# Causal multi-query attention, cross-attention and routed expert feed-forward on two sequences

A Trainium2 kernel in raw Bass, and a series of changes to it. Each change is traced through the code, then its result is given.

`plan_side` lays out one global list of positions: two idle slots, sixteen tile slots holding the 288 attention steps, and three idle slots. Positions also carry side stages for the same and neighbouring tiles, such as projections, transposes, cross-attention and norms. `pe`, `dve`, `act` and `pool` all walk this list, taking the side stages 0, 2, 3 and 3 positions late. Scores rotate through three `S` banks, value sums through two `O` banks, and side jobs through three `W` banks, with `side_ready`, `act_freed`, `dve_freed`, `ot_ready` and similar semaphores ordering producer and consumer. After the walk, rows are routed to experts, scattered to sorted order in DRAM, passed through the expert feed-forward and stored to their original places.

## The inputs

The reference program's inputs, by name, type and shape:

~~~text
x: float32 [2, 1024, 256]
ctx_1024: float32 [2, 77, 256]
L0_attn_g1: float32 [256]
L0_attn_Wq: float32 [1024, 256]
L0_attn_Wkv: float32 [128, 256]
L0_attn_Wout: float32 [256, 1024]
L0_attn_g2: float32 [256]
L0_xattn_W_q: float32 [256, 256]
L0_xattn_b_q: float32 [256]
L0_xattn_W_k: float32 [256, 256]
L0_xattn_b_k: float32 [256]
L0_xattn_W_v: float32 [256, 256]
L0_xattn_b_v: float32 [256]
L0_xattn_W_out: float32 [256, 256]
L0_xattn_b_out: float32 [256]
L0_ffn_w_router: float32 [256, 4]
L0_ffn_w_v: float32 [4, 256, 2048]
L0_ffn_w_proj: float32 [4, 1024, 256]
~~~

## The kernel

This version passes the check below. Parts that the changes do not touch are left out, as marked.

~~~python
from contextlib import ExitStack
import concourse.bass as bass
from concourse import mybir
F32 = mybir.dt.float32
F32R = mybir.dt.float32r
I32 = mybir.dt.int32
ACT = mybir.ActivationFunctionType
ALU = mybir.AluOpType
AX = mybir.AxisListType
P = 128
BATCH, SEQ, DIM = 2, 1024, 256
TOKENS = BATCH * SEQ
TILES = TOKENS // P
TPB = SEQ // P
CH = DIM // P
HEADS, DH = 16, 64
GROUPS = 4
HPG = HEADS // GROUPS
QKV = HEADS * DH + 2 * DH
NQ = 3
QB = QKV // NQ
HPB = QB // DH
CTX, CPAD = 77, 80
XH, XD = 16, 16
HK = XH * CPAD
HKC = HK // P
SB = 4 * CPAD
EXP, HID = 4, 1024
SORTED = TOKENS // P + EXP - 1
ROW = DIM + 1
EPS = 1e-5
SIM_SCALE = 16.0
NEG = -1e30
RING = 4
KV = TPB + 2
XS = 4
WB = 3
STAGES = [
    ("xattn_out", 0, -3, 0.00), ("heads_out", 3, -1, 0.02), ("z2_turn", 0, -2, 0.04),
    ("q_turn", 0, 1, 0.06), ("q_turn", 1, 1, 0.09), ("out_turn", 0, -1, 0.12), ("out_turn", 1, -1, 0.14),
    ("x2_logits", 0, -3, 0.15), ("q_turn", 2, 1, 0.17), ("norm_x", 0, 2, 0.19),
    ("q_turn", 3, 1, 0.21), ("q_turn", 4, 1, 0.23),
    ("heads_out", 0, 0, 0.26), ("out_proj", 0, -1, 0.27), ("z_turn", 0, 2, 0.30),
    ("scores", 0, -2, 0.33), ("scores", 1, -2, 0.37), ("xa_norm", 0, -1, 0.39),
    ("scores", 2, -2, 0.41), ("scores", 3, -2, 0.45),
    ("qkv", 0, 2, 0.48), ("x1_stats", 0, -1, 0.50), ("heads_out", 1, 0, 0.51), ("qkv", 1, 2, 0.53),
    ("probs_exp", 0, -2, 0.55), ("qkv", 2, 2, 0.57), ("z2_norm", 0, -1, 0.59), ("qkv_squares", 0, 2, 0.61),
    ("probs_sum", 0, -2, 0.63), ("qkv_sums", 0, 2, 0.66), ("probs_norm", 0, -2, 0.69),
    ("heads_out", 2, 0, 0.76), ("q_norm", 0, 2, 0.80), ("probs_turn", 0, -2, 0.83),
    ("q_high", 0, 2, 0.86), ("probs_turn", 1, -2, 0.88), ("q_low", 0, 2, 0.92), ("probs_turn", 2, -2, 0.94),
]
READER = {
    "z_turn": ["act"], "qkv": ["act"] * 3, "q_turn": ["act", "dve", "act", "dve", "act"],
    "heads_out": ["dve"] * 4, "out_turn": ["act"] * 2, "out_proj": ["dve"], "z2_turn": ["act"],
    "scores": ["dve"] * 4, "probs_turn": ["act", "dve", "act"], "xattn_out": ["dve"],
}
LN = 4
AHEAD = 3
LATER = {"pe": 0, "dve": 2, "act": 3, "pool": 3}
IDLE_POSITIONS = 8
MIN_POSITIONS = 4
FIRST_SLOT, LAST_SLOT = -2, TILES - 1 + 3
def plan_steps():
    steps, start = [], []
    for t in range(TILES):
        for g in range(GROUPS):
            start.append(len(steps))
            steps += [(t, g, j) for j in range(t % TPB + 1)]
    start.append(len(steps))
    return steps, start
def plan_side(start, freed):
    positions, side = [], []
    counts = {e: sum(1 for q, _ in freed if q == e) for e in ("act", "dve")}
    for slot in range(FIRST_SLOT, LAST_SLOT + 1):
        if 0 <= slot < TILES:
            own = range(start[GROUPS * slot], start[GROUPS * (slot + 1)])
            ks = []
            for n, k in enumerate(own):
                ks += [k] + [None] * (max(len(own), MIN_POSITIONS) * (n + 1) // len(own) - len(ks) - 1)
        else:
            ks = [None] * IDLE_POSITIONS
        here = [[] for _ in ks]
        for name, part, shift, at in sorted(STAGES, key=lambda s: s[3]):
            t = slot + shift
            if not 0 <= t < TILES:
                continue
            job = None
            if name in READER:
                e = READER[name][part]
                counts[e] += 1
                job = len(freed)
                freed.append((e, counts[e]))
            here[int(at * len(ks))].append((name, part, t, job))
        positions += ks
        side += here
    return positions, side
def build(nc, x, wqkv_t, wout_t, g1, g2, ctx_t, xwq, xwk_t, xwv_t, xwout_t, biases, xbout,
          wr_t, w_v, w_proj, out):
    steps, group_start = plan_steps()
    N_STEPS = len(steps)
    setup = [("kv", m) for m in range(4)]
    for b in range(BATCH):
        setup += [("g", b, c, n) for c in range(CH) for n in range(4)]
        setup += [("bias", b, n) for n in range(4)]
        setup += [("v", b, n) for n in range(HKC)]
    freed = []
    for s in setup:
        e = "dve" if s[0] == "kv" else "act"
        freed.append((e, 1 + sum(1 for q, _ in freed if q == e)))
    positions, side = plan_side(group_start, freed)
    group_end = {group_start[n + 1] - 1: n for n in range(len(group_start) - 1)}
    job_of = {(name, part, t): job for here in side for name, part, t, job in here}
    N_SIDE = len(freed)
    x_rows = x.rearrange("(t p) d -> p t d", p=P)
    with ExitStack() as keep:
        def sem(name):
            return keep.enter_context(nc.semaphore(name))
        def sb(ctx, name, shape, dt=F32):
            return ctx.enter_context(nc.sbuf_tensor(name, shape, dt))
# ... lines 120 to 143 left out
        G = [sb(early, f"G{b}", [P, CH, HK]) for b in range(BATCH)]
        BI = [sb(early, f"BI{b}", [P, HK], F32R) for b in range(BATCH)]
        VP = [sb(early, f"VP{b}", [P, HKC, DIM]) for b in range(BATCH)]
# ... lines 147 to 234 left out
        S = [keep.enter_context(nc.psum_tensor(f"S{n}", [P, 512], F32)) for n in range(AHEAD)]
        O = [keep.enter_context(nc.psum_tensor(f"O{n}", [P, 512], F32)) for n in range(2)]
        W = [keep.enter_context(nc.psum_tensor(f"W{n}", [P, 512], F32)) for n in range(WB)]
        HT = [W[2], S[2]]
        sorted_rows = nc.dram_tensor("sorted_rows", [SORTED * P, ROW], F32, kind="Internal").ap()
# ... lines 240 to 324 left out
        def freed_wait(eng, job):
            if job >= WB:
                who, n = freed[job - WB]
                eng.wait_ge(act_freed if who == "act" else dve_freed, n)
        def store(pool, n):
            pool.wait_ge(res_ready, n + 1)
            pool.indirect_dma_start(out=out, out_offset=bass.IndirectOffsetOnAxis(
                ap=xs[:, n % XS, DIM:ROW].bitcast(I32), axis=0), in_=res[:, n % 2, :], in_offset=None,
                bounds_check=TOKENS - 1, oob_is_err=False).then_inc(stored[n % 2], 16)
        def program(engine):
            for n in range(len(positions) + LATER[engine]):
                k = positions[n] if n < len(positions) else None
                m = n - LATER[engine]
                yield k, side[m] if m >= 0 else []
        def freed_count(name, part, t):
            return freed[job_of[name, part, t]][1]
        def job_count(name, part, t):
            return job_of[name, part, t] + 1
        @block.sync
        def _(sp):
            for b in range(BATCH):
                sp.dma_start(xall[:, b * TPB:(b + 1) * TPB, 0:DIM], x_rows[:, b * TPB:(b + 1) * TPB, :])\
                    .then_inc(x_in[b], 16)
            sp.dma_start(wk[:], xwk_t.rearrange("(c p) n -> p c n", p=P)).then_inc(wk_in, 16)
            sp.dma_start(wv[:], xwv_t.rearrange("(c p) n -> p c n", p=P)).then_inc(wk_in, 16)
            sp.dma_start(ctxs[:], ctx_t.rearrange("(c p) n -> p c n", p=P)).then_inc(wk_in, 16)
            sp.dma_start(bcol[:], biases).then_inc(wk_in, 16)
            sp.dma_start(wq2[:], xwq.rearrange("(c p) n -> p c n", p=P)).then_inc(wk_in, 16)
            sp.dma_start(wo2[:], xwout_t.rearrange("(c p) n -> p c n", p=P)).then_inc(wk_in, 16)
            sp.dma_start(wout[:], wout_t.rearrange("(c p) n -> p c n", p=P)).then_inc(wo_in, 16)
            sp.wait_ge(consts, 14)
            for n in range(SORTED):
                sp.dma_start(sorted_rows[n * P:(n + 1) * P, :], pad_row[:]).then_inc(pad_out, 16)
            sp.wait_ge(logit_ready, TILES)
            sp.wait_ge(act_done, 1)
            sp.wait_ge(pe_done, 1)
            for n in range(EXP * CH):
                e, c = n // CH, n % CH
                if n >= 2:
                    sp.wait_ge(wlo_ready, n - 1)
                sp.dma_start(raw[:, n % 2, :], w_v[e, c * P:(c + 1) * P, :]).then_inc(raw_in[n % 2], 16)
                if c == 0:
                    sp.dma_start(wps[:, e], w_proj[e].rearrange("(c p) n -> p c n", p=P)).then_inc(ffn_w, 16)
            sp.wait_ge(scattered, 16 * TILES)
            for n in range(SORTED):
                if n >= XS:
                    sp.wait_ge(stored[(n - XS) % 2], 16 * ((n - XS) // 2 + 1))
                sp.dma_start(xs[:, n % XS, :], sorted_rows[n * P:(n + 1) * P, :]).then_inc(xs_in[n % XS], 16)
        @block.gpsimd
        def _(pool):
            nc.gpsimd.memset(ident[:], 0.0).then_inc(consts, 1)
            nc.gpsimd.memset(tri[:], 1.0).then_inc(consts, 1)
            nc.gpsimd.memset(own[:], 1.0).then_inc(consts, 1)
            nc.gpsimd.memset(rowm[:], 0.0).then_inc(consts, 1)
            nc.gpsimd.memset(half[:], -0.5).then_inc(consts, 1)
# ... lines 380 to 411 left out
            def root():
                nonlocal n_root
                n_root += 1
                pool.wait_ge(ln_step, n_root)
                if n_root > LN:
                    pool.wait_ge(ln_step, n_root)
                nc.gpsimd.tensor_tensor(rs2[:, n_root % LN, :], ri2[:, n_root % LN, :], half[:, 0:1], ALU.pow).then_inc(ln_root, 1)
            for k, stages in program("pool"):
# ... lines 420 to 424 left out
                for name, part, t, job in stages:
# ... lines 426 to 431 left out
                    elif name == "q_low":
                        pool.wait_ge(qhi_ready, t + 1)
                        pool.wait_ge(qlo_ready, t + 1)
                        if t >= KV:
                            pool.wait_ge(pv_done, group_start[GROUPS * TPB * ((t - KV) // TPB + 1)])
                        vs = t % KV
                        nc.gpsimd.tensor_copy(vhi[:, vs, 0:DH], qhl[:, HEADS + 1, 0, :].bitcast(F32)).then_inc(v_ready, 1)
# ... lines 439 to 441 left out
                    elif name == "xa_norm":
                        pool.wait_ge(xa_ready, t + 1)
                        nc.gpsimd.tensor_tensor(xa[:], xa[:], g2b[:], ALU.mult).then_inc(xa_step, 1)
                        pool.wait_ge(xa_step, t + 1)
                        nc.gpsimd.tensor_tensor(xall[:, t, 0:DIM], xall[:, t, 0:DIM], xa[:], ALU.add)\
                            .then_inc(x1_ready, 1)
                    elif name == "x1_stats":
                        root()
                    elif name == "z2_norm":
                        pool.wait_ge(z2_ready, t + 1)
                        nc.gpsimd.tensor_tensor(xall[:, t, 0:DIM], xall[:, t, 0:DIM], boutb[:], ALU.add)\
                            .then_inc(x1b_ready, 1)
                    elif name == "probs_norm":
                        pool.wait_ge(rsm_ready, t + 1)
                        nc.gpsimd.tensor_tensor(sc[:], sc[:], rsm[:].unsqueeze(2).broadcast_to([P, XH, CPAD]),
                                                ALU.mult).then_inc(pn_ready, 1)
                    elif name == "xattn_out":
                        root()
            pool.wait_ge(pad_out, 16 * SORTED)
            pool.wait_ge(x2_ready, TILES)
            pool.wait_ge(logit_ready, TILES)
            nc.gpsimd.iota(tnum_i[:], pattern=[[1, SORTED + 1]], base=0, channel_multiplier=0).then_inc(tile_num, 1)
            pool.wait_ge(pos_ready, 1)
            for t in range(TILES):
                pool.indirect_dma_start(out=sorted_rows, out_offset=bass.IndirectOffsetOnAxis(ap=pos_i[:, t:t + 1], axis=0),
                                        in_=xall[:, t, :], in_offset=None).then_inc(scattered, 16)
            for n in range(SORTED):
                pool.wait_ge(f_step, n + 1)
                nc.gpsimd.tensor_tensor(frs[:], fri[:], half[:, 0:1], ALU.pow).then_inc(f_root, 1)
                if n >= 2:
                    store(pool, n - 2)
            store(pool, SORTED - 2)
            store(pool, SORTED - 1)
            for n in range(2):
                pool.wait_ge(stored[n], 16 * ((SORTED - n + 1) // 2))
        @block.scalar
        def _(act):
            def carry_off(G_):
                act.wait_ge(pv_done, group_start[G_ + 1])
                if G_ >= 2:
                    act.wait_ge(rl_ready, G_ - 1)
                nc.scalar.copy(oT[0:DH + 1, G_ % 2, :], O[G_ % 2][0:DH + 1, :]).then_inc(ot_ready, 1)
            act.dma_start(wqkv[:], wqkv_t.rearrange("(c p) n -> p c n", p=P)).then_inc(w_in, 16)
            act.dma_start(g1c[:], g1).then_inc(w_in, 16)
            for job, s in enumerate(setup):
                if s[0] == "kv":
                    continue
                act.wait_ge(side_ready, job + 1)
                w = W[job % WB]
                if s[0] == "g":
                    _, b, c, n = s
                    nc.scalar.copy(G[b][:, c, n * SB:(n + 1) * SB], w[:, 0:SB]).then_inc(act_freed, 1)
                elif s[0] == "bias":
                    _, b, n = s
                    if b > 0 and n == 0:
                        act.wait_ge(bias_step, 5 * b)
                    nc.scalar.copy(braw[:, n * SB:(n + 1) * SB], w[:, 0:SB]).then_inc(act_freed, 1)
                else:
                    _, b, n = s
                    nc.scalar.copy(VP[b][:, n, :], w[:, 0:DIM]).then_inc(act_freed, 1)
            for n, (k, stages) in enumerate(program("act")):
                if k is not None:
                    act.wait_ge(s_ready, k + 1)
                    if k >= RING:
                        act.wait_ge(pl_ready, k - RING + 1)
                    nc.scalar.activation(pr[:, k % RING, :], S[k % AHEAD][:], ACT.Exp, scale=SIM_SCALE)\
                        .then_inc(p_ready, 1)
                if 0 <= n - AHEAD < len(positions) and positions[n - AHEAD] in group_end:
                    carry_off(group_end[positions[n - AHEAD]])
                for name, part, t, job in stages:
                    if name == "z_turn":
                        act.wait_ge(side_ready, job + 1)
                        if t >= 1:
                            act.wait_ge(side_ready, job_count("qkv", 2, t - 1))
                        nc.scalar.copy(zT[:].rearrange("p c n -> p (c n)"), W[job % WB][:, 0:DIM]).then_inc(act_freed, 1)
                    elif name == "qkv":
                        act.wait_ge(side_ready, job + 1)
                        if t >= 1 and part == 0:
                            act.wait_ge(qn_ready, t)
                            act.wait_ge(sq_ready, t)
                        nc.scalar.copy(qraw[:, part * QB:(part + 1) * QB], W[job % WB][:, 0:QB]).then_inc(act_freed, 1)
                    elif name == "qkv_squares":
                        act.wait_ge(act_freed, freed_count("qkv", 2, t))
                        if t >= 1:
                            act.wait_ge(ss_ready, t)
                        nc.scalar.activation(sq[:], qraw[:], ACT.Square).then_inc(sq_ready, 1)
                    elif name == "q_high":
                        act.wait_ge(qn_ready, t + 1)
                        if t >= 1:
                            act.wait_ge(side_ready, job_count("q_turn", 4, t - 1))
                            act.wait_ge(v_ready, 2 * t)
                            act.wait_ge(kdup_ready, 2 * t)
                        nc.scalar.copy(qhl[:, :, 0, :], qn[:]).then_inc(qhi_ready, 1)
                    elif name == "q_turn" and part in (0, 2):
                        act.wait_ge(side_ready, job + 1)
                        if t >= 2:
                            act.wait_ge(s_ready, group_start[GROUPS * (t - 1)])
                        nc.scalar.copy(qT[t % 2][:, 4 * part:4 * part + 4, :].rearrange("p h q -> p (h q)"),
                                       W[job % WB][:]).then_inc(act_freed, 1)
                    elif name == "q_turn" and part == 4:
                        act.wait_ge(side_ready, job + 1)
                        if t >= KV:
                            act.wait_ge(s_ready, group_start[GROUPS * TPB * ((t - KV) // TPB + 1)])
                        nc.scalar.copy(kT[:, t % KV].rearrange("p a k -> p (a k)"), W[job % WB][:, 0:2 * P])\
                            .then_inc(act_freed, 1)
                    elif name == "out_turn":
                        act.wait_ge(side_ready, job + 1)
                        if t >= 1 and part == 0:
                            act.wait_ge(side_ready, job_count("out_proj", 0, t - 1))
                        nc.scalar.copy(onT[:, 4 * part:4 * part + 4, :].rearrange("p c q -> p (c q)"), W[job % WB][:])\
                            .then_inc(act_freed, 1)
                    elif name == "z2_turn":
                        act.wait_ge(side_ready, job + 1)
                        if t >= 1:
                            act.wait_ge(side_ready, job_count("scores", 3, t - 1))
                        nc.scalar.copy(z2T[:].rearrange("p c n -> p (c n)"), W[job % WB][:, 0:DIM]).then_inc(act_freed, 1)
                    elif name == "probs_exp":
                        act.wait_ge(sc_ready, t + 1)
                        nc.scalar.activation(sc[:], sc[:], ACT.Exp).then_inc(pe_ready, 1)
                    elif name == "probs_turn" and part != 1:
                        act.wait_ge(side_ready, job + 1)
                        if t >= 1 and part == 0:
                            act.wait_ge(side_ready, job_count("xattn_out", 0, t - 1))
                        c = min(4, HKC - 4 * part)
                        nc.scalar.copy(pT[:, 4 * part:4 * part + c, :].rearrange("p c q -> p (c q)"),
                                       W[job % WB][:, 0:c * P]).then_inc(act_freed, 1)
            act.wait_ge(act_freed, max(n for e, n in freed if e == "act"))
            act.wait_ge(pe_ready, TILES)
            act.wait_ge(qhi_ready, TILES)
            act.sem_inc(act_done, 1)
            for n in range(EXP * CH):
                act.wait_ge(raw_in[n % 2], 16 * (n // 2 + 1))
                nc.scalar.copy(whi[:, n // CH, n % CH, :], raw[:, n % 2, :]).then_inc(whi_ready, 1)
            def rows_high(n):
                act.wait_ge(f_turn, n + 1)
                if n >= 1:
                    act.wait_ge(up_ready, 2 * n)
                nc.scalar.copy(fzh[:].rearrange("p c n -> p (c n)"), W[0][:, 0:DIM]).then_inc(fzh_ready, 1)
            def hidden_out(n):
                for c in range(2):
                    act.wait_ge(h_turned, 2 * n + c + 1)
                    if n >= 1 and c == 0:
                        act.wait_ge(down_ready, n)
                    nc.scalar.copy(hT[:, 4 * c:4 * c + 4, :].rearrange("p c q -> p (c q)"), HT[c][:]).then_inc(hT_ready, 1)
            rows_high(0)
            for n in range(SORTED):
                act.wait_ge(up_ready, 2 * n + 1)
                if n >= 2:
# ... lines 590 to 598 left out
        def _(dve):
# ... lines 600 to 602 left out
            def own_step(ins):
                nonlocal n_self
                n_self += 1
                ins.then_inc(ln_self, 1)
                dve.wait_ge(ln_self, n_self)
            def root_of(src):
                nonlocal n_ln
                n_ln += 1
                n = n_ln % LN
                own_step(nc.vector.bn_stats(st2[:], src))
                own_step(nc.vector.bn_aggr(mv2[:, n, :], st2[:]))
                if n_ln > LN:
                    dve.wait_ge(ln_root, n_ln - LN)
                nc.vector.tensor_scalar(ri2[:, n, :], mv2[:, n, 1:2], EPS, None, ALU.add).then_inc(ln_step, 1)
            def normed(out_, src):
                nonlocal n_used
                n_used += 1
                dve.wait_ge(ln_root, n_used)
                return nc.vector.tensor_scalar(out_, src, mv2[:, n_used % LN, 0:1], rs2[:, n_used % LN, :],
                                               ALU.subtract, ALU.mult)
# ... lines 623 to 634 left out
            dve.wait_ge(stats_ok, 2 * TILES)
            nc.vector.tensor_scalar(rin[:], mv[:, :, 1], 1.0 + EPS, EPS * EPS, ALU.mult, ALU.add).then_inc(stats_in, 1)
            dve.wait_ge(w_in, 32)
            for c in range(CH):
                nc.vector.tensor_scalar(wqkv[:, c, :], wqkv[:, c, :], g1c[:, c:c + 1], None, ALU.mult).then_inc(wq_scaled, 1)
            dve.wait_ge(wk_in, 16 * 6)
            for m in range(CH):
                nc.vector.tensor_copy(bqb[:, m, :], bcol[:, 0, m:m + 1].broadcast_to([P, P])).then_inc(bd_ready, 1)
            for m in range(4):
                dve.wait_ge(side_ready, m + 1)
                src = W[m % WB][:, 0:BATCH * CTX].rearrange("p (b k) -> p b k", b=BATCH)
                nc.vector.tensor_scalar(kvT[:, m, :, 0:CTX], src, bcol[:, 1 + m // CH, m % CH:m % CH + 1],
                                        0.25 if m < CH else 1.0, ALU.add, ALU.mult).then_inc(dve_freed, 1)
            dve.wait_ge(dve_freed, 4)
            dve.wait_ge(own_ok, 2)
            dve.wait_ge(consts, 14)
            for b in range(BATCH):
# ... lines 652 to 664 left out
                dve.wait_ge(bias_step, 5 * b + 3)
                nc.vector.tensor_scalar(blo[:], blo[:], rowm[:, 1:2], None, ALU.mult).then_inc(bias_step, 1)
                dve.wait_ge(bias_step, 5 * b + 4)
                nc.vector.scalar_tensor_tensor(out=BI[b][:], in0=bhi[:].bitcast(F32), scalar=rowm[:, 0:1], in1=blo[:],
                                               op0=ALU.mult, op1=ALU.add).then_inc(bias_step, 1)
            nc.vector.tensor_scalar(pick[:], ones[:], rowm[:, 0:1], rowm[:, 1:2], ALU.mult, ALU.add).then_inc(bias_step, 1)
            dve.wait_ge(bias_step, 5 * BATCH + 1)
            dve.wait_ge(side_ready, len(setup))
            dve.wait_ge(act_freed, len(setup) - 4)
            nc.vector.memset(vhi[:, :, DH:DH + 2].bitcast(F32), 1.0).then_inc(dconst, 1)
            nc.vector.memset(vlo[:, :, DH:DH + 2].bitcast(F32), 0.0).then_inc(dconst, 1)
            dve.wait_ge(rstd_ok, 1)
            diag = 0
            for k, stages in program("dve"):
# ... lines 679 to 691 left out
                for name, part, t, job in stages:
                    if name == "norm_x":
                        if t >= 2:
                            dve.wait_ge(side_ready, job_count("z_turn", 0, t - 2))
                        nc.vector.tensor_scalar(z[t % 2][:], xall[:, t, 0:DIM], mv[:, t, 0:1], rstd[:, t:t + 1],
                                                ALU.subtract, ALU.mult).then_inc(z_ready, 1)
                    elif name == "qkv_sums":
                        dve.wait_ge(sq_ready, t + 1)
                        if t >= 1:
                            dve.wait_ge(ssc_ready, t)
                        nc.vector.tensor_reduce(ss[:], sq[:].rearrange("p (h d) -> p h d", d=DH), AX.X, ALU.add)\
                            .then_inc(ss_ready, 1)
                        dve.wait_ge(ss_ready, t + 1)
                        if t >= 1:
                            dve.wait_ge(rn_ready, t)
                        nc.vector.tensor_tensor(ssc[:], ss[:], floor[:], ALU.max).then_inc(ssc_ready, 1)
                    elif name == "q_norm":
                        dve.wait_ge(rn_ready, t + 1)
                        if t >= 1:
                            dve.wait_ge(qhi_ready, t)
                            dve.wait_ge(qlo_ready, t)
                        nc.vector.tensor_tensor(qn[:], qraw[:].rearrange("p (h d) -> p h d", d=DH),
                                                rn[:].unsqueeze(2).broadcast_to([P, HEADS + 2, DH]), ALU.mult)\
                            .then_inc(qn_ready, 1)
                    elif name == "q_low":
                        dve.wait_ge(qhi_ready, t + 1)
                        nc.vector.tensor_tensor(qhl[:, :, 1, :], qn[:], qhl[:, :, 0, :].bitcast(F32), ALU.subtract)\
                            .then_inc(qlo_ready, 1)
                        dve.wait_ge(qlo_ready, t + 1)
                        for n in range(2):
                            nc.vector.tensor_copy(kdup[:, n], qhl[:, HEADS, n, :].bitcast(F32).unsqueeze(1).broadcast_to([P, 2, DH]))\
                                .then_inc(kdup_ready, 1)
                    elif name == "q_turn" and part in (1, 3):
                        dve.wait_ge(side_ready, job + 1)
                        if t >= 2:
                            dve.wait_ge(s_ready, group_start[GROUPS * (t - 1)])
                        nc.vector.tensor_copy(qT[t % 2][:, 4 * part:4 * part + 4, :].rearrange("p h q -> p (h q)"),
                                              W[job % WB][:]).then_inc(dve_freed, 1)
                    elif name == "probs_turn" and part == 1:
                        dve.wait_ge(side_ready, job + 1)
                        nc.vector.tensor_copy(pT[:, 4:8, :].rearrange("p c q -> p (c q)"), W[job % WB][:]).then_inc(dve_freed, 1)
                    elif name == "heads_out":
                        dve.wait_ge(side_ready, job + 1)
                        src = W[job % WB][:, 0:HPG * (DH + 1)].rearrange("p (h d) -> p h d", d=DH + 1)
                        nc.vector.reciprocal(rl[:], src[:, :, DH]).then_inc(rl_ready, 1)
                        dve.wait_ge(rl_ready, GROUPS * t + part + 1)
                        if t >= 2 and part == 0:
                            dve.wait_ge(side_ready, job_count("out_turn", 1, t - 2))
                        nc.vector.tensor_tensor(
                            on[t % 2][:, part * DIM:(part + 1) * DIM].rearrange("p (h d) -> p h d", d=DH),
                            src[:, :, 0:DH], rl[:].unsqueeze(2).broadcast_to([P, HPG, DH]), ALU.mult)\
                            .then_inc(dve_freed, 1)
                    elif name == "out_proj":
                        dve.wait_ge(side_ready, job + 1)
                        if t >= 1:
                            dve.wait_ge(xa_ready, t)
                        nc.vector.tensor_copy(xc[:], W[job % WB][:, 0:DIM]).then_inc(dve_freed, 1)
                        dve.wait_ge(dve_freed, freed[job][1])
                        root_of(xc[:])
                    elif name == "xa_norm":
                        if t >= 1:
                            dve.wait_ge(x1_ready, t)
                        normed(xa[:], xc[:]).then_inc(xa_ready, 1)
                    elif name == "x1_stats":
                        dve.wait_ge(x1_ready, t + 1)
                        root_of(xall[:, t, 0:DIM])
                    elif name == "z2_norm":
                        if t >= 1:
                            dve.wait_ge(side_ready, job_count("z2_turn", 0, t - 1))
                        normed(z2[:], xall[:, t, 0:DIM]).then_inc(z2_ready, 1)
                    elif name == "scores":
                        dve.wait_ge(side_ready, job + 1)
                        if t >= 1 and part == 0:
                            dve.wait_ge(side_ready, job_count("probs_turn", 2, t - 1))
                        src = W[job % WB][:, 0:SB].rearrange("p (h k) -> p h k", k=CPAD)
                        nc.vector.tensor_reduce(mx[:, 4 * part:4 * part + 4], src, AX.X, ALU.max).then_inc(mx_ready, 1)
                        dve.wait_ge(mx_ready, 4 * t + part + 1)
                        nc.vector.tensor_tensor(sc[:, 4 * part:4 * part + 4, :], src,
                                                mx[:, 4 * part:4 * part + 4].unsqueeze(2).broadcast_to([P, 4, CPAD]),
                                                ALU.subtract).then_inc(dve_freed, 1)
                        if part == 3:
                            dve.wait_ge(dve_freed, freed[job][1])
                            dve.sem_inc(sc_ready, 1)
                    elif name == "probs_sum":
                        dve.wait_ge(pe_ready, t + 1)
                        nc.vector.tensor_reduce(sm[:], sc[:], AX.X, ALU.add).then_inc(sm_ready, 1)
                        dve.wait_ge(sm_ready, t + 1)
                        if t >= 1:
                            dve.wait_ge(pn_ready, t)
                        nc.vector.reciprocal(rsm[:], sm[:]).then_inc(rsm_ready, 1)
                    elif name == "xattn_out":
                        dve.wait_ge(side_ready, job + 1)
                        dve.wait_ge(x1b_ready, t + 1)
                        nc.vector.tensor_tensor(xall[:, t, 0:DIM], xall[:, t, 0:DIM], W[job % WB][:, 0:DIM], ALU.add)\
                            .then_inc(dve_freed, 1)
                        dve.wait_ge(dve_freed, freed[job][1])
                        dve.sem_inc(x2_ready, 1)
                        root_of(xall[:, t, 0:DIM])
# ... lines 790 to 798 left out
            def r(ins):
                nonlocal n_r
                n_r += 1
                ins.then_inc(route, 1)
                dve.wait_ge(route, n_r)
# ... lines 804 to 812 left out
            N_OH = n_r
# ... lines 814 to 840 left out
            def f(ins):
                nonlocal n_f
                n_f += 1
                ins.then_inc(f_self, 1)
                dve.wait_ge(f_self, n_f)
# ... lines 846 to 849 left out
            def norm_rows(n):
                src = xs[:, n % XS, 0:DIM]
                dve.wait_ge(xs_in[n % XS], 16 * (n // XS + 1))
                f(nc.vector.bn_stats(fst[:], src))
                f(nc.vector.bn_aggr(fmv[:], fst[:]))
                nc.vector.tensor_scalar(fri[:], fmv[:, 1:2], EPS, None, ALU.add).then_inc(f_step, 1)
                dve.wait_ge(f_root, n + 1)
                if n >= 1:
                    dve.wait_ge(f_turn, n)
                nc.vector.tensor_scalar(fz[:], src, fmv[:, 0:1], frs[:], ALU.subtract, ALU.mult).then_inc(fz_ready, 1)
            def rows_low(n):
                dve.wait_ge(fzh_ready, n + 1)
                nc.vector.tensor_tensor(fzl[:].rearrange("p c n -> p (c n)"), W[0][:, 0:DIM],
                                        fzh[:].rearrange("p c n -> p (c n)").bitcast(F32), ALU.subtract)\
                    .then_inc(fzT_ready, 1)
            def add_rows(n):
                dve.wait_ge(down_ready, n + 1)
                if n >= 2:
                    dve.wait_ge(stored[n % 2], 16 * (n // 2))
                nc.vector.tensor_tensor(res[:, n % 2, :], xs[:, n % XS, 0:DIM], W[1][:, 0:DIM], ALU.add)\
                    .then_inc(res_ready, 1)
# ... lines 871 to 886 left out
        def _(pe):
# ... lines 888 to 919 left out
            def scores_of(k):
                t, g, j = steps[k]
                if k >= AHEAD:
                    pe.wait_ge(p_ready, k - AHEAD + 1)
                if g == 0 and j == 0:
                    pe.wait_ge(act_freed, freed_count("q_turn", 4, t))
                    pe.wait_ge(dve_freed, freed_count("q_turn", 3, t))
                ks = (t - t % TPB + j) % KV
                q = qT[t % 2][:, HPG * g:HPG * (g + 1), :].rearrange("p h q -> p (h q)")
                nc.tensor.matmul(S[k % AHEAD][:], kT[:, ks, 0, :], q, start=True, stop=False)
                nc.tensor.matmul(S[k % AHEAD][:], kT[:, ks, 1, :], q, start=False, stop=True).then_inc(s_ready, 1)
            def values_of(k):
                t, g, j = steps[k]
                G_ = GROUPS * t + g
                o = O[G_ % 2][0:DH + 1, :]
                if j == 0:
                    if G_ >= 2:
                        pe.wait_ge(ot_ready, G_ - 1)
                    if g == 0:
                        pe.wait_ge(v_ready, 2 * (t + 1))
# ... lines 940 to 944 left out
                pe.wait_ge(pl_ready, k + 1)
                nc.tensor.matmul(o, vhi[:, vs, 0:DH + 1], pl[:, k % RING, :], start=False, stop=last).then_inc(pv_done, 1)
            for k, stages in program("pe"):
                if k == 0:
# ... lines 949 to 954 left out
                for name, part, t, job in stages:
# ... lines 956 to 962 left out
                    elif name == "qkv":
                        pe.wait_ge(act_freed, freed_count("z_turn", 0, t))
                        freed_wait(pe, job)
                        for c in range(CH):
# ... lines 967 to 978 left out
                    elif name == "heads_out":
                        pe.wait_ge(ot_ready, GROUPS * t + part + 1)
                        freed_wait(pe, job)
                        for h in range(HPG):
# ... lines 983 to 986 left out
                    elif name == "out_turn":
                        pe.wait_ge(dve_freed, freed_count("heads_out", 3, t))
                        freed_wait(pe, job)
                        for c in range(4):
# ... lines 991 to 993 left out
                    elif name == "out_proj":
                        pe.wait_ge(act_freed, freed_count("out_turn", 1, t))
                        freed_wait(pe, job)
                        for c in range(8):
# ... lines 998 to 1005 left out
                    elif name == "scores":
                        pe.wait_ge(act_freed, freed_count("z2_turn", 0, t))
                        freed_wait(pe, job)
                        w = W[job % WB][:, 0:SB]
# ... lines 1010 to 1022 left out
                    elif name == "xattn_out":
                        pe.wait_ge(act_freed, freed_count("probs_turn", 2, t))
                        pe.wait_ge(dve_freed, freed_count("probs_turn", 1, t))
                        freed_wait(pe, job)
                        for c in range(HKC):
# ... lines 1028 to 1038 left out
            def turn_rows(n):
                pe.wait_ge(fz_ready, n + 1)
                if n >= 1:
                    pe.wait_ge(fzT_ready, n)
                for c in range(CH):
                    mm = nc.tensor.transpose(W[0][:, c * P:(c + 1) * P], fz[:, c * P:(c + 1) * P], ident[:])
                mm.then_inc(f_turn, 1)
            def up(n):
# ... lines 1047 to 1050 left out
                for part, banks in ((0, S[0:2]), (1, O)):
                    for q in range(2):
                        if n >= 1:
                            pe.wait_ge(gate_ready if part == 0 else h_ready, 2 * (n - 1) + q + 1)
                        for m, (rows, w, c) in enumerate(passes):
                            at = expert * (CH * 2 * HID) + (c * 2 * HID + part * HID + q * 512)
# ... lines 1057 to 1060 left out
            def turn_hidden(n):
                pe.wait_ge(h_ready, 2 * n + 2)
                for q in range(2):
                    if n >= 1:
                        pe.wait_ge(hT_ready, 2 * (n - 1) + q + 1)
                    for c in range(4):
                        mm = nc.tensor.transpose(HT[q][:, c * P:(c + 1) * P],
                                                 gate[:, n % 2, (4 * q + c) * P:(4 * q + c + 1) * P], ident[:])
                    mm.then_inc(h_turned, 1)
            def down(n, expert):
                if n >= 1:
                    pe.wait_ge(res_ready, n)
                flat = wps[:].rearrange("p e c n -> p (e c n)")
                for c in range(HID // P):
                    if c % 4 == 0:
                        pe.wait_ge(hT_ready, 2 * n + c // 4 + 1)
                    at = expert * (HID // P * DIM) + c * DIM
                    mm = nc.tensor.matmul(W[1][:, 0:DIM], hT[:, c, :], flat[:, bass.ds(at, DIM)],
                                          start=c == 0, stop=c == HID // P - 1)
                mm.then_inc(down_ready, 1)
# ... lines 1081 to 1092 left out
ONEHOT_STEPS = 10
ROUTE_STEPS = 46
def kernel(**inputs):
# ... lines 1096 to 1119 left out
    for name, a in arrays.items():
        a = np.ascontiguousarray(a)
        feed[f"in_{name}"] = a
        args[name] = nc.dram_tensor(f"in_{name}", a.shape, mybir.dt.from_np(a.dtype), kind="ExternalInput").ap()
    out = nc.dram_tensor("out_0", (TOKENS, DIM), F32, kind="ExternalOutput").ap()
# ... lines 1125 to 1128 left out
~~~

## The check

Each version is built for the chip and then run in the instruction-level simulator with its race detector on. The run must end, and the outputs must be finite and agree with the reference within bounds. A version can fail by a data race (a PSUM bank conflict among them), a semaphore race, a deadlock, NaN or inf, wrong values, a read of memory that it has not written, or a refusal by the build. The simulator fills memory that was never written with NaN and refuses most reads of bytes that still belong to an earlier tile.

## Change 1, to the kernel above

~~~diff
--- before.py
+++ after.py
@@ -58,7 +58,7 @@
 AHEAD = 3
 LATER = {"pe": 0, "dve": 2, "act": 3, "pool": 3}
 IDLE_POSITIONS = 8
-MIN_POSITIONS = 4
+MIN_POSITIONS = 12
 FIRST_SLOT, LAST_SLOT = -2, TILES - 1 + 3
 def plan_steps():
     steps, start = [], []
@@ -75,13 +75,20 @@
         if 0 <= slot < TILES:
             own = range(start[GROUPS * slot], start[GROUPS * (slot + 1)])
             ks = []
-            for n, k in enumerate(own):
-                ks += [k] + [None] * (max(len(own), MIN_POSITIONS) * (n + 1) // len(own) - len(ks) - 1)
+            most = len(own) - AHEAD
+            for n, k in enumerate(own[:most]):
+                ks += [k] + [None] * (max(most, MIN_POSITIONS - AHEAD) * (n + 1) // most - len(ks) - 1)
+            ks += own[most:]
         else:
             ks = [None] * IDLE_POSITIONS
         here = [[] for _ in ks]
-        for name, part, shift, at in sorted(STAGES, key=lambda s: s[3]):
-            t = slot + shift
+        placed = []
+        for name, part, shift, at in STAGES:
+            n = int(at * len(ks))
+            if name == "heads_out" and shift == 0 and 0 <= slot < TILES:
+                n = max(n, ks.index(start[GROUPS * slot + part + 1] - 1) + 1)
+            placed.append((n, at, name, part, slot + shift))
+        for n, at, name, part, t in sorted(placed):
             if not 0 <= t < TILES:
                 continue
             job = None
@@ -90,7 +97,7 @@
                 counts[e] += 1
                 job = len(freed)
                 freed.append((e, counts[e]))
-            here[int(at * len(ks))].append((name, part, t, job))
+            here[n].append((name, part, t, job))
         positions += ks
         side += here
     return positions, side
@@ -733,6 +740,8 @@
                     elif name == "heads_out":
                         dve.wait_ge(side_ready, job + 1)
                         src = W[job % WB][:, 0:HPG * (DH + 1)].rearrange("p (h d) -> p h d", d=DH + 1)
+                        if part > 0 or t > 0:
+                            dve.wait_ge(dve_freed, freed_count("heads_out", (part - 1) % GROUPS, t if part else t - 1))
                         nc.vector.reciprocal(rl[:], src[:, :, DH]).then_inc(rl_ready, 1)
                         dve.wait_ge(rl_ready, GROUPS * t + part + 1)
                         if t >= 2 and part == 0:
~~~

The change raises `MIN_POSITIONS` to 12, packs each tile's last `AHEAD` steps together, places `heads_out` after its group's last step, and adds a `dve_freed` wait before `rl` is rewritten. Two things are to be checked: whether `carry_off` can raise `ot_ready` while `pe` waits in `heads_out`, and whether the added wait names a `heads_out` that `dve` has already issued.

In tiles 0 and 8, `most` is 1: the first step takes index 0, eight empty positions follow, and the other three take indices 9 to 11. The `max` puts `heads_out` parts 0 to 2 at indices 3, 10 and 11, behind group ends at 0, 9 and 10. Tiles 1 and 9 give 3, 6 and 10 behind ends at 1, 5 and 9. Part 3 opens the next slot. `act` calls `carry_off` three positions after a group's last position p, before the stages of `side[p]`. By then it has needed from `pe` only jobs issued before p, `pv_done` through p, and scores at most three steps past p, the lead the `AHEAD` banks of `S` allow; its `rl_ready` wait names the group two back, whose `heads_out` also stands before p. No `heads_out` behind p withholds these.

The added wait names part - 1, or for part 0 the previous tile's part 3. Part 3 stands at index 0, part 0 at index 3 or later, and parts ascend. The named `tensor_tensor` is therefore already in `dve`'s queue, and its `dve_freed` increment shows `rl` has been read before `reciprocal` rewrites it.

Verdict: it passes the check.

Result: the version passed the check.

## Change 2, to the kernel above

~~~diff
--- before.py
+++ after.py
@@ -506,8 +506,8 @@
                         act.wait_ge(pl_ready, k - RING + 1)
                     nc.scalar.activation(pr[:, k % RING, :], S[k % AHEAD][:], ACT.Exp, scale=SIM_SCALE)\
                         .then_inc(p_ready, 1)
-                if 0 <= n - AHEAD < len(positions) and positions[n - AHEAD] in group_end:
-                    carry_off(group_end[positions[n - AHEAD]])
+                    if k - AHEAD in group_end:
+                        carry_off(group_end[k - AHEAD])
                 for name, part, t, job in stages:
                     if name == "z_turn":
                         act.wait_ge(side_ready, job + 1)
~~~

The change moves the `carry_off` call under `if k is not None` and triggers it by step `k - AHEAD` instead of by the position `AHEAD` places back. Two things are to be checked: whether every group in `group_end`, the last included, still gets its `carry_off`, and whether each `ot_ready` increment comes before any `act` wait on work `pe` issues after that group's `heads_out`.

The steps number 2 × 4 × 36 = 288, so `k` runs from 0 to 287. `group_end` has 64 keys; tile 15 has eight steps per group, and its last two keys are 279 for group 62 and 287 for group 63. The test `k - AHEAD in group_end` meets 279 at step 282. To meet 287 it would need step 290, which does not exist, and the empty positions behind step 287 no longer reach the test. Groups 0 to 62 get their `carry_off`; group 63 gets none.

Every tile has at least `MIN_POSITIONS = 4` steps, so no empty position stands inside a tile and step `k - 3` is exactly three positions back. For the first 63 groups the copy comes before the stages of the group's last position, ahead of later work.

For group 63, `pe` takes `heads_out` part 3 of tile 15 at index 0 of slot 16. It waits for `GROUPS * t + part + 1` = 64 on `ot_ready`, which stays at 63. `z2_turn` for tile 14 stands next behind it on `pe`, so `act`'s wait for that job's `side_ready` also lasts forever.

Verdict: it deadlocks.

Result: the version deadlocked.

~~~text
DeadlockException: Deadlock detected!
simulate(): machine quiescent with 16 timeline(s) still parked — deadlock:
  Core 0: PE is stuck at I-11494 (EventSemaphore, just before kernel.py:983): ot_ready (Sem136) is 63 and must be >= 64. Everything found on thi
~~~

## Change 3, to the kernel above

~~~diff
--- before.py
+++ after.py
@@ -476,7 +476,11 @@
                 pool.wait_ge(stored[n], 16 * ((SORTED - n + 1) // 2))
         @block.scalar
         def _(act):
+            carried = set()
             def carry_off(G_):
+                if G_ in carried or (G_ == len(group_start) - 2 and False):
+                    return
+                carried.add(G_)
                 act.wait_ge(pv_done, group_start[G_ + 1])
                 if G_ >= 2:
                     act.wait_ge(rl_ready, G_ - 1)
@@ -499,15 +503,17 @@
                 else:
                     _, b, n = s
                     nc.scalar.copy(VP[b][:, n, :], w[:, 0:DIM]).then_inc(act_freed, 1)
-            for n, (k, stages) in enumerate(program("act")):
+            seen_last = False
+            for k, stages in program("act"):
+                seen_last = seen_last or k == N_STEPS - 1
                 if k is not None:
                     act.wait_ge(s_ready, k + 1)
                     if k >= RING:
                         act.wait_ge(pl_ready, k - RING + 1)
                     nc.scalar.activation(pr[:, k % RING, :], S[k % AHEAD][:], ACT.Exp, scale=SIM_SCALE)\
                         .then_inc(p_ready, 1)
-                if 0 <= n - AHEAD < len(positions) and positions[n - AHEAD] in group_end:
-                    carry_off(group_end[positions[n - AHEAD]])
+                    if k - AHEAD in group_end:
+                        carry_off(group_end[k - AHEAD])
                 for name, part, t, job in stages:
                     if name == "z_turn":
                         act.wait_ge(side_ready, job + 1)
@@ -565,6 +571,10 @@
                         c = min(4, HKC - 4 * part)
                         nc.scalar.copy(pT[:, 4 * part:4 * part + c, :].rearrange("p c q -> p (c q)"),
                                        W[job % WB][:, 0:c * P]).then_inc(act_freed, 1)
+                if k is None and seen_last:
+                    for e in sorted(group_end):
+                        if e > N_STEPS - 1 - AHEAD and group_end[e] not in carried:
+                            carry_off(group_end[e])
             act.wait_ge(act_freed, max(n for e, n in freed if e == "act"))
             act.wait_ge(pe_ready, TILES)
             act.wait_ge(qhi_ready, TILES)
~~~

The change triggers `carry_off` by step `k - AHEAD`, records finished groups in `carried`, and carries off the remaining groups at the first empty position after the last step. Two things are to be checked: whether every group gets exactly one `carry_off`, in order, and whether `act` reaches each one without first waiting on a `side_ready` count that `pe` raises only after that group's `heads_out`.

`group_end` has 64 keys, the last two being 279 and 287 of 288 steps. Groups 0 to 62 meet `k - AHEAD in group_end` in ascending order, group 62 at step 282. Only 287 exceeds `N_STEPS - 1 - AHEAD` = 284, so the tail branch takes group 63 alone. `seen_last` is set at step 287, and `carried` blocks a repeat at the later empty positions. The `and False` term never returns early. Each group is copied once, in order.

Each tile has at least four steps and no empty position, so step `k` is three positions behind step `k - 3`. `act` reaches `carry_off` before the stages of the group's last position p; `heads_out` parts 0 to 2 stand at p + 1.

Group 63 ends at position 303. `act` copies it at position 304 after `side[301]`, whose jobs `pe` issues before its own position 304, where `heads_out` part 3 of tile 15 waits for 64. The copy's other waits are `pv_done` 288, from the steps through position 303, and `rl_ready` 62, from `heads_out` part 1 of tile 15 at position 288. None lies behind that `heads_out`.

Verdict: it passes the check.

Result: the version passed the check.

## Change 4, on top of change 1

~~~diff
--- before.py
+++ after.py
@@ -36,18 +36,18 @@
 XS = 4
 WB = 3
 STAGES = [
-    ("xattn_out", 0, -3, 0.00), ("heads_out", 3, -1, 0.02), ("z2_turn", 0, -2, 0.04),
-    ("q_turn", 0, 1, 0.06), ("q_turn", 1, 1, 0.09), ("out_turn", 0, -1, 0.12), ("out_turn", 1, -1, 0.14),
-    ("x2_logits", 0, -3, 0.15), ("q_turn", 2, 1, 0.17), ("norm_x", 0, 2, 0.19),
-    ("q_turn", 3, 1, 0.21), ("q_turn", 4, 1, 0.23),
-    ("heads_out", 0, 0, 0.26), ("out_proj", 0, -1, 0.27), ("z_turn", 0, 2, 0.30),
-    ("scores", 0, -2, 0.33), ("scores", 1, -2, 0.37), ("xa_norm", 0, -1, 0.39),
-    ("scores", 2, -2, 0.41), ("scores", 3, -2, 0.45),
-    ("qkv", 0, 2, 0.48), ("x1_stats", 0, -1, 0.50), ("heads_out", 1, 0, 0.51), ("qkv", 1, 2, 0.53),
-    ("probs_exp", 0, -2, 0.55), ("qkv", 2, 2, 0.57), ("z2_norm", 0, -1, 0.59), ("qkv_squares", 0, 2, 0.61),
-    ("probs_sum", 0, -2, 0.63), ("qkv_sums", 0, 2, 0.66), ("probs_norm", 0, -2, 0.69),
-    ("heads_out", 2, 0, 0.76), ("q_norm", 0, 2, 0.80), ("probs_turn", 0, -2, 0.83),
-    ("q_high", 0, 2, 0.86), ("probs_turn", 1, -2, 0.88), ("q_low", 0, 2, 0.92), ("probs_turn", 2, -2, 0.94),
+    ("heads_out", 3, -1, 0.00), ("probs_turn", 0, -3, 0.02), ("probs_turn", 1, -3, 0.04),
+    ("q_norm", 0, 1, 0.05), ("probs_turn", 2, -3, 0.06), ("z2_turn", 0, -2, 0.08),
+    ("out_turn", 0, -1, 0.10), ("q_high", 0, 1, 0.11), ("out_turn", 1, -1, 0.12), ("q_low", 0, 1, 0.16),
+    ("xattn_out", 0, -3, 0.18), ("norm_x", 0, 2, 0.22), ("heads_out", 0, 0, 0.26),
+    ("out_proj", 0, -1, 0.28), ("z_turn", 0, 2, 0.34),
+    ("scores", 0, -2, 0.36), ("q_turn", 0, 1, 0.38), ("x2_logits", 0, -3, 0.27),
+    ("scores", 1, -2, 0.40), ("q_turn", 1, 1, 0.42), ("scores", 2, -2, 0.44), ("xa_norm", 0, -1, 0.45),
+    ("q_turn", 2, 1, 0.46), ("scores", 3, -2, 0.48), ("q_turn", 3, 1, 0.50), ("heads_out", 1, 0, 0.51),
+    ("q_turn", 4, 1, 0.54), ("x1_stats", 0, -1, 0.56), ("qkv", 0, 2, 0.58), ("probs_exp", 0, -2, 0.60),
+    ("qkv", 1, 2, 0.62), ("probs_sum", 0, -2, 0.65), ("qkv", 2, 2, 0.66), ("z2_norm", 0, -1, 0.68),
+    ("qkv_squares", 0, 2, 0.72), ("heads_out", 2, 0, 0.76), ("qkv_sums", 0, 2, 0.78),
+    ("probs_norm", 0, -2, 0.70),
 ]
 READER = {
     "z_turn": ["act"], "qkv": ["act"] * 3, "q_turn": ["act", "dve", "act", "dve", "act"],
~~~

The change rewrites `STAGES`, moving `q_norm`, `q_high`, `q_low` and `probs_turn` one slot later and giving most stages new places within their slots. Two things are to be checked: whether both `q_turn` waits in `scores_of` can be met before a tile's first step without `pe` blocking its own producers, and whether the `normed` calls still follow the order of the `root_of` calls.

In a 12-position tile the next tile's `q_norm`, `q_high` and `q_low` take indices 0, 1 and 1, and `q_turn` parts 0 to 4 take 4, 5, 5, 6 and 6. `dve` copies part 3 at its index 8 and `act` part 4 at its index 9. `scores_of` for the next tile's first step reuses the `S` bank of `own[-3]`, which stands at index 9, so `pe` has issued `side[6]` before it. To get there `act` needs the exp of `own[-3]`, a score of the current tile that needs no later `q_turn`. In tiles of L = 16 to 32, `int(0.54 * L) + 3` is below L - 3. Tile 0's `q_turn` jobs lie in idle slot -1. Both waits can be met.

On `dve`, sorting gives `xattn_out` 0.18, `x2_logits` 0.27, `out_proj` 0.28, `xa_norm` 0.45, `x1_stats` 0.56 and `z2_norm` 0.68. These six keep the shifts and relative order of the version it starts from. `xa_norm` directly follows `out_proj`'s `root_of`, and `z2_norm` that of `x1_stats`, so `n_used` picks the matching `mv2` slot.

Verdict: it passes the check.

Result: the version passed the check.

## Change 5, on top of change 3

~~~diff
--- before.py
+++ after.py
@@ -58,7 +58,7 @@
 AHEAD = 3
 LATER = {"pe": 0, "dve": 2, "act": 3, "pool": 3}
 IDLE_POSITIONS = 8
-MIN_POSITIONS = 4
+MIN_POSITIONS = 16
 FIRST_SLOT, LAST_SLOT = -2, TILES - 1 + 3
 def plan_steps():
     steps, start = [], []
~~~

The change raises `MIN_POSITIONS` from 4 to 16, so that short tiles have empty positions between their steps. Two things are to be checked: whether `act` reaches the `carry_off` at step `k - AHEAD` without first waiting on `side_ready` for jobs that `pe` issues after that group's `heads_out`, and whether `values_of` finds `ot_ready` raised before it reuses an `O` bank.

Tile 0 has four steps, and 16 positions put them at indices 0, 4, 8 and 12. Group 0 ends at step 0, so `k - AHEAD in group_end` first holds at step 3, index 12. The empty positions between do not help: that test sits under `if k is not None`, and the tail branch needs `seen_last`. `heads_out` part 0 and `z_turn` for tile 2 both land at index 4, in that order. Setup makes 48 jobs and 18 side jobs precede them, so they are jobs 66 and 67.

`act` takes `side[4]` at its index 7, where `z_turn` waits for `side_ready` 68. `pe` has finished 66 jobs and stands at index 4 in `heads_out`, waiting for `ot_ready` 1. That increment is in `carry_off(0)`, five positions further on for `act`. `act` waits for job 67, which `pe` issues only after job 66; `pe` waits for the copy that `act` makes only after `z_turn`.

`values_of` for group 2 needs the same `ot_ready` 1 for `O[0]`, but step 2 is at index 8, which `pe` does not reach.

Verdict: it deadlocks.

Result: the version deadlocked.

~~~text
DeadlockException: Deadlock detected!
simulate(): machine quiescent with 15 timeline(s) still parked — deadlock:
  Core 0: ACT waits for PE, PE waits for ACT.
  Core 0: ACT is stuck at I-996 (EventSemaphore, just before kernel.py:522): side_ready (Sem110) is 66 and must be >= 68. PE I-6981 (Matmult, kernel.py:993) would add 1, but comes 4 instructions after I-6977, where PE is stuck; 381 more instructions would add to i
~~~
